# A change to a kernel

A Trainium2 kernel in raw Bass. Each change is traced through the code before it is run; then its result is given, and at the end why.

## The inputs

From the reference program:

~~~python
kernel_name = 'mk_macaron_d1_jaxref_r8_4f4652'
~~~

The reference program's inputs, by name, type and shape:

~~~text
L0_attn_x: float32 [4, 256, 256]
L0_attn_Wr: float32 [256, 256]
L0_attn_Wk: float32 [256, 256]
L0_attn_Wv: float32 [256, 256]
L0_attn_Wg: float32 [256, 256]
L0_attn_Wo: float32 [256, 256]
L0_attn_time_decay: float32 [16, 16]
L0_attn_time_first: float32 [16, 16]
L0_attn_tm_k: float32 [256]
L0_attn_tm_v: float32 [256]
L0_attn_tm_r: float32 [256]
L0_attn_tm_g: float32 [256]
L0_attn_ln_w: float32 [256]
L0_attn_ln_b: float32 [256]
L0_ffn_gate_weight: float32 [16, 256]
L0_ffn_e_score_correction_bias: float32 [16]
L0_ffn_gate_proj: float32 [16, 176, 256]
L0_ffn_up_proj: float32 [16, 176, 256]
L0_ffn_down_proj: float32 [16, 256, 176]
L0_ffn_shared_gate_w: float32 [352, 256]
L0_ffn_shared_up_w: float32 [352, 256]
L0_ffn_shared_down_w: float32 [256, 352]
~~~

## The kernel

This version passes the check below. Parts that the changes do not touch are left out, as marked.

~~~python
from contextlib import ExitStack
import concourse.bass as bass
import numpy as np
from concourse import mybir
F32 = mybir.dt.float32
F32R = mybir.dt.float32r
ALU = mybir.AluOpType
ACT = mybir.ActivationFunctionType
AX_X = mybir.AxisListType.X
P = 128
BATCH, SEQ, C = 4, 256, 256
TOKENS = BATCH * SEQ
HALVES = 2
N = TOKENS // HALVES
HB = BATCH // HALVES
K = C // P
HEADS, D = 16, 16
E, I, GROUPS, TOP_GROUPS, TOP_K, N_SHARED = 16, 176, 4, 2, 6, 2
ROUTE_SCALE = 2.5
EPS = 1e-5
SHARED_TILES = -(-I * N_SHARED // P)
EXPERT_TILES = E * I // P
TILES = SHARED_TILES + EXPERT_TILES
PASSES = 2 * HALVES
STEPS = PASSES * TILES
WCOLS = 2 * K * P + C
# ... lines 27 to 34 stand in the diff
C_PAR = C_RSTG + TT * GROUPS
# ... lines 36 to 50 stand in the diff
    with ctx:
        def sb(name, shape, dt=F32):
            return ctx.enter_context(nc.sbuf_tensor(name, shape, dt))
        def pb(name, shape):
            return ctx.enter_context(nc.psum_tensor(name, shape, F32))
# ... lines 56 to 70 stand in the diff
        eps = sb("eps", [P, 1])
        lam = sb("lam", [P, K])
        decay = sb("decay", [P, K])
        decay_t = sb("decay_t", [P, K, N])
# ... lines 75 to 81 left out
        w_hi = sb("w_hi", [P, WR, WCOLS], F32R)
        w_lo = sb("w_lo", [P, WR, WCOLS], F32R)
        hf = sb("hf", [P, K, N])
        h_hi = sb("h_hi", [P, 2, K, N], F32R)
        h_lo = sb("h_lo", [P, 2, K, N], F32R)
        sil = sb("sil", [P, BR, N])
        inter = sb("inter", [P, BR, N])
        in_hi = sb("in_hi", [P, BR, N], F32R)
# ... lines 90 to 96 stand in the diff
        pair = sb("pair", [P, 2, TT * GROUPS, 2])
        g4 = sb("g4", [P, 8, TT, GROUPS])
        g1 = sb("g1", [P, 8, TT])
        rt = sb("rt", [P, 5, TT, E])
# ... lines 101 to 103 left out
        ha = sb("ha", [P, K, N])
        xx = sb("xx", [P, K, N])
        xm = sb("xm", [P, 2, K, N])
        xm_hi = sb("xm_hi", [P, 2, K, N], F32R)
        xm_lo = sb("xm_lo", [P, 2, K, N], F32R)
        proj = {m: sb(f"{m}_t", [P, K, N]) for m in MIX}
        v_hi, v_lo = xm_hi[:, 0], xm_lo[:, 0]
# ... lines 111 to 116 stand in the diff
        G = pb("G", [P, N])
        U = pb("U", [P, N])
        CB = pb("CB", [P, N])
        O = pb("O", [P, N])
        A = [pb("A0", [P, N]), pb("A1", [P, N])]
        c_loaded, aw_loaded, sel_loaded = sem("c_loaded"), sem("aw_loaded"), sem("sel_loaded")
        x_loaded = [sem(f"x_loaded{half}") for half in range(HALVES)]
        w_loaded = [sem(f"w_loaded{i}") for i in range(RAW)]
        eps_set, lam_done, decay_done, dt_set, dt_done = (
# ... lines 126 to 133 stand in the diff
        sil_done, up_done, scaled_done = sem("sil_done"), sem("up_done"), sem("scaled_done")
        in_hi_done, in_lo_done, ffn_added = sem("in_hi_done"), sem("in_lo_done"), sem("ffn_added")
        logits_done, tanh_done, route_step, comb_done, comb_tr, comb_t_done = (
            sem(n) for n in ("logits_done", "tanh_done", "route_step", "comb_done", "comb_tr", "comb_t_done"))
        xx_done, xm_done, xm_hi_done, xm_lo_done, proj_mm, proj_out = (
# ... lines 139 to 146 stand in the diff
        block = ctx.enter_context(nc.Block())
        def half_x(half):
            return x[:, :, half * N:(half + 1) * N]
        def over_k(ap):
            return ap.unsqueeze(1).broadcast_to([P, K, N])
        def experts_before(s):
# ... lines 153 to 163 stand in the diff
            for s in range(STEPS):
                if s >= RAW:
                    sp.wait_ge(w_lo_done, s - RAW + 1)
                sp.dma_start(w_raw[:, s % RAW, :], w_d[s % TILES]).then_inc(w_loaded[s % RAW], 16)
# ... lines 168 to 176 left out
        def _(pool):
# ... lines 178 to 185 left out
            def split_w(s):
                pool.wait_ge(w_loaded[s % RAW], 16 * (s // RAW + 1))
                pool.wait_ge(w_hi_done, s + 1)
                if s >= WR:
# ... lines 190 to 204 stand in the diff
            act.wait_ge(c_loaded, 16)
            td = cst[:, C_PAR:C_PAR + K]
            nc.scalar.activation(lam[:], td, ACT.Exp).then_inc(lam_done, 1)
# ... lines 208 to 222 stand in the diff
                    act.wait_ge(u_done, (p - 1) * TILES)
                nc.scalar.copy(h_hi[:, p % 2], hf[:]).then_inc(h_hi_done, 1)
            def route(p):
                act.wait_ge(logits_done, p + 1)
                if p:
                    act.wait_ge(comb_done, p)
                nc.scalar.activation(score[:], A[0][:, 0:TT * E].rearrange("p (t e) -> p t e", t=TT),
                                     ACT.Tanh, scale=0.5).then_inc(tanh_done, 1)
            def route_out(p):
                act.wait_ge(comb_tr, p + 1)
                if p >= 2:
                    act.wait_ge(cb_done, (p - 1) * EXPERT_TILES)
                nc.scalar.copy(comb_t[:, p % 2], A[1][0:2 * E, :]).then_inc(comb_t_done, 1)
# ... lines 236 to 253 left out
            def mix_high(a, m):
                i = len(MIX) * a + m
                act.wait_ge(xm_done, 2 * (i + 1))
                if i >= 2:
                    act.wait_ge(proj_mm, K * (i - 1))
                if m < 2 and a:
                    act.wait_ge(vb_done, UNITS * a)
                    act.wait_ge(wo_mm, K * a)
                nc.scalar.copy(xm_hi[:, m % 2], xm[:, m % 2]).then_inc(xm_hi_done, 1)
            def project_out(a, m):
                for k in range(K):
                    i = K * (len(MIX) * a + m) + k
                    act.wait_ge(proj_mm, i + 1)
                    if a:
                        act.wait_ge(o_gated, K)
                    func = ACT.Tanh if MIX[m] == "g" else ACT.Copy
                    nc.scalar.activation(proj[MIX[m]][:, k, :], A[k][:], func,
                                         scale=0.5 if MIX[m] == "g" else 1.0).then_inc(proj_out, 1)
# ... lines 272 to 279 stand in the diff
                    act.wait_ge(wo_mm, K * a + k + 1)
# ... lines 281 to 329 stand in the diff
            def link(ins):
# ... lines 331 to 360 stand in the diff
                nc.vector.tensor_tensor(h_lo[:, p % 2], hf[:], h_hi[:, p % 2].bitcast(F32),
                                        ALU.subtract).then_inc(h_lo_done, 1)
            def top(values, thr, k, resets, out, t1, t2, cnt):
# ... lines 364 to 368 left out
                link(nc.vector.tensor_reduce(cnt, out, AX_X, ALU.add))
                link(nc.vector.tensor_scalar(cnt, cnt, -1.0, float(k), ALU.mult, ALU.add))
                link(nc.vector.tensor_tensor_scan(t2.rearrange(flat), resets, t1.rearrange(flat), 0.0,
                                                  ALU.mult, ALU.add))
# ... lines 373 to 380 stand in the diff
                by_two = choice[:].rearrange("p t (g a b) -> p (t g) a b", g=GROUPS, b=2)
                link(nc.vector.tensor_tensor(pair[:, 0], by_two[:, :, :, 0], by_two[:, :, :, 1], ALU.max))
# ... lines 383 to 391 left out
                hi1, lo1, hi2, lo2, thr, cnt = (g1[:, i] for i in range(6))
# ... lines 393 to 396 left out
                link(nc.vector.tensor_tensor(lo1, lo1, lo2, ALU.max))
# ... lines 398 to 403 stand in the diff
                                             choice[:].rearrange("p t (g i) -> p (t g) i", g=GROUPS),
                                             in_group, ALU.mult))
                for tt in range(TT):
# ... lines 407 to 413 stand in the diff
                link(nc.vector.reciprocal(g1[:, 6], cnt))
                link(nc.vector.tensor_tensor(rt[:, 3], rt[:, 4],
                                             g1[:, 6].unsqueeze(2).broadcast_to([P, TT, E]), ALU.mult))
                link(nc.vector.tensor_scalar(rt[:, 4], rt[:, 3], ROUTE_SCALE, None, ALU.mult))
# ... lines 418 to 438 left out
            def shift(a):
# ... lines 440 to 442 left out
                nc.vector.tensor_tensor(x4[:, :, 1:SEQ], h4[:, :, 0:SEQ - 1], h4[:, :, 1:SEQ],
                                        ALU.subtract).then_inc(xx_done, 1)
                nc.vector.tensor_tensor(x4[:, :, 0:1], h4[:, :, 1:2], h4[:, :, 0:1],
                                        ALU.subtract).then_inc(xx_done, 1)
            def mix(a, m):
# ... lines 448 to 453 stand in the diff
                    dve.wait_ge(og_lo_done, a)
                for k in range(K):
# ... lines 456 to 465 stand in the diff
                                        ALU.add).then_inc(gate_sig, 1)
                for k in range(K):
# ... lines 468 to 478 stand in the diff
                                            ALU.mult).then_inc(diag_v, 1)
            def add_diag(a, k):
                i = K * a + k
                dve.wait_ge(red_done, UNITS * a + D * (k + 1))
                dve.wait_ge(diag_v, i + 1)
                nc.vector.tensor_tensor(ysb[:, k, :], O[:], ha[:, k, :], ALU.add).then_inc(o_added, 1)
                dve.wait_ge(o_added, i + 1)
# ... lines 486 to 513 stand in the diff
                                            ALU.mult, ALU.add).then_inc(z_step, 1)
                dve.wait_ge(z_step, K * (a + 1))
                for k in range(K):
                    xk = x[:, k, a * N:(a + 1) * N]
                    nc.vector.tensor_tensor(xk, xk, ha[:, k, :], ALU.add).then_inc(att_added, 1)
            dve.wait_ge(c_loaded, 16)
            dve.wait_ge(decay_done, 1)
            dve.wait_ge(dt_set, 2)
# ... lines 522 to 533 stand in the diff
                    if t == AT_SPLIT:
# ... lines 535 to 577 stand in the diff
            def three(out, w_h, w_l, m_h, m_l, first, last):
# ... lines 579 to 588 stand in the diff
                mm.then_inc(ln_var, 1)
            def logits(p):
                pe.wait_ge(ln_h, NORM[f"f{p}"] + 1)
                for tt in range(TT):
                    for k in range(K):
                        mm = nc.tensor.matmul(A[0][:, tt * E:(tt + 1) * E], hf[:, k, tt * P:(tt + 1) * P],
# ... lines 595 to 620 stand in the diff
                    return
                if t == SHARED_TILES:
                    pe.wait_ge(comb_t_done, p + 1)
# ... lines 624 to 627 left out
            def down(s):
# ... lines 629 to 633 left out
                for c in range(K):
                    at = 2 * K * P + c * P
                    mm = three(Y[:, c, :], w_hi[:, s % WR, at:at + P], w_lo[:, s % WR, at:at + P],
                               in_hi[:, s % BR, :], in_lo[:, s % BR, :], t == 0, t == TILES - 1)
                mm.then_inc(down_done, 1)
            def project(a, m):
                i = len(MIX) * a + m
                pe.wait_ge(xm_hi_done, i + 1)
                pe.wait_ge(xm_lo_done, i + 1)
                for c in range(K):
                    if m:
                        pe.wait_ge(proj_out, K * (i - 1) + c + 1)
                    for k in range(K):
                        cols = slice(c * P, (c + 1) * P)
                        mm = three(A[c][:], aw_hi[:, m, k, cols], aw_lo[:, m, k, cols],
                                   xm_hi[:, m % 2, k, :], xm_lo[:, m % 2, k, :], k == 0, k == K - 1)
                    mm.then_inc(proj_mm, 1)
            def diag(a):
                pe.wait_ge(ruk_done, K * (a + 1))
                for k in range(K):
                    pe.wait_ge(proj_out, K * len(MIX) * (a + 1))
                    nc.tensor.matmul(A[k][:], head_ones, xx[:, k, :], start=True, stop=True).then_inc(diag_mm, 1)
            def spread_v(a, n):
                i = UNITS * a + n
# ... lines 658 to 676 stand in the diff
                pe.wait_ge(kv_done, UNITS * (a + 1))
                for c in range(K):
                    for k in range(K):
                        cols = slice(c * P, (c + 1) * P)
                        mm = three(A[c][:], aw_hi[:, 4, k, cols], aw_lo[:, 4, k, cols],
                                   og_hi[:, k, :], og_lo[:, k, :], k == 0, k == K - 1)
# ... lines 683 to 754 stand in the diff
    exp = (np.arange(2 * E) % E)[:, None] == unit_expert[None, :]
    return c, sel, exp.astype(np.float32).reshape(2 * E, EXPERT_TILES, P)
# ... lines 757 to 769 left out
    c, sel, exp = constants()
# ... lines 771 to 785 left out
~~~

## The check

Each version is built for the chip and then run in the instruction-level simulator with its race detector on. The run must end, and the outputs must be finite and agree with the reference within bounds. A version can fail by a data race, a semaphore race, a deadlock, NaN or inf, wrong values, a read of memory that it has not written, or a refusal by the build. The simulator fills memory that was never written with NaN and refuses most reads of bytes that still belong to an earlier tile. The race detector takes semaphore waits and drains, with what follows from them, as order. Queue order serves between TensorE's matmuls and transposes, except in the row-tile case below; on another engine it does not order a compute instruction's write after an earlier compute instruction's read, whatever the distance. It also counts as data races, when nothing orders them, two engines on one PSUM bank and 32-partition quadrant, reads included; two matmuls from different row tiles of one tiling mode into one bank and quadrant; and two Pool instructions in which different Q7 cores both read or both write the same 16 partitions, the cores being counted from each operand's start partition. A wait on an engine's compute instruction covers its earlier compute instructions. Most reads of SBUF or PSUM bytes last written under another tensor's name are refused, padding included.

## Change 1, to the kernel above

~~~diff
--- before.py
+++ after.py
@@ -27,8 +27,7 @@
 TT = N // P
 UNITS = K * D
 RAW, WR, BR, PR = 3, 3, 2, 3
-C_ONES, C_HEAD, C_IDENT, C_RED = 0, P, 2 * P, 3 * P
-C_GATE = C_RED + D * P
+C_ONES, C_HEAD, C_IDENT, C_GATE = 0, P, 2 * P, 3 * P
 C_BIAS = C_GATE + K * E
 C_RSTE = C_BIAS + E
 C_RSTG = C_RSTE + TT * E
@@ -36,15 +35,20 @@
 PARAMS = ("time_decay", "time_first", "tm_v", "tm_k", "tm_r", "tm_g", "ln_w", "ln_b")
 C_END = C_PAR + K * len(PARAMS)
 MIX = ("v", "k", "r", "g")
-AT_SPLIT = 6
-AT_LN_NEXT, AT_ROUTE_NEXT = 12, 13
-AT_ATT_LN, AT_PROJ = 1, 2
-AT_UNITS, UNITS_PER_STEP = 6, 3
-AT_POST = AT_UNITS + -(-(UNITS + 2) // UNITS_PER_STEP)
-AT_OUT_LN = AT_POST + 1
-AT_FFN_LN = AT_OUT_LN + 1
-AT_ROUTE = AT_FFN_LN + 1
-assert AT_ROUTE < TILES
+AT_SPLIT, AT_NORM_B = 5, 8
+AT_NORM_A, AT_MIX, AT_PREP, AT_UNITS = 1, 3, 6, 7
+SLOTS_PER_STEP, SCAN_LAG, READ_LAG, SUM_LAG = 3, 1, 2, 4
+SLOTS = UNITS + SUM_LAG
+AT_OUT = AT_UNITS + -(-SLOTS // SLOTS_PER_STEP)
+AT_NORM_O, AT_NORM_F = AT_OUT + 1, AT_OUT + 3
+assert AT_NORM_F + 2 < TILES
+def route_part(s, part):
+    for p, first in ((1, AT_NORM_B + 2), (2, TILES + AT_NORM_F + 2), (3, 2 * TILES + AT_NORM_F + 2)):
+        if s == first + part:
+            return p
+    if s == part:
+        return 0
+    return None
 NORM = {"f0": 0, "f1": 1, "a0": 2, "o0": 3, "f2": 4, "a1": 5, "o1": 6, "f3": 7}
 def macaron(nc, x_d, w_d, aw_d, c_d, sel_d, exp_d, out_d):
     ctx = ExitStack()
@@ -56,15 +60,13 @@
         def sem(name):
             return ctx.enter_context(nc.semaphore(name))
         cst = sb("cst", [P, C_END])
-        sel_j = sb("sel_j", [P, D, P], F32R)
+        sel_j = sb("sel_j", [P, 2, D, P], F32R)
         sel_e = sb("sel_e", [2 * E, EXPERT_TILES, P], F32R)
         ones_c = cst[:, C_ONES:C_ONES + P]
         head_ones = cst[:, C_HEAD:C_HEAD + P]
         ident = cst[:, C_IDENT:C_IDENT + P]
         gate_t = cst[:, C_GATE:C_GATE + K * E].rearrange("p (k e) -> p k e", k=K)
         bias = cst[:, C_BIAS:C_BIAS + E]
-        def red_j(j):
-            return cst[:, C_RED + j * P:C_RED + (j + 1) * P]
         def par(name, k):
             at = C_PAR + K * PARAMS.index(name) + k
             return cst[:, at:at + 1]
@@ -90,7 +92,9 @@
         in_lo = sb("in_lo", [P, BR, N], F32R)
         xc = sb("xc", [P, K, N])
         sq = sb("sq", [P, K, N])
-        sd = sb("sd", [P, N])
+        var_t = sb("var_t", [P, N // 32, 32])
+        sd = sb("sd", [P, N // 32])
+        rsd = sb("rsd", [P, N // 32])
         rstd = sb("rstd", [P, N])
         score = sb("score", [P, TT, E])
         choice = sb("choice", [P, TT, E])
@@ -111,6 +115,7 @@
         kv = early[:, 0:2 * N].rearrange("p (r t) -> p r t", r=2)
         state = sb("state", [P, 2, N + 1])
         rs = early[:, 2 * N:].rearrange("p (r t) -> p r t", r=PR)
+        rs_hi, rs_lo = xm_hi[:, 1], xm_lo[:, 1]
         og, og_hi, og_lo = xm[:, 1], xm_hi[:, 1], xm_lo[:, 1]
         ysb = xm[:, 0]
         Y = pb("Y", [P, K, N])
@@ -126,8 +131,9 @@
             sem("eps_set"), sem("lam_done"), sem("decay_done"), sem("dt_set"), sem("dt_done"))
         state0_set = sem("state0_set")
         aw_hi_done, aw_lo_done = sem("aw_hi_done"), sem("aw_lo_done")
-        ln_mean, ln_xc, ln_sq, ln_var, ln_sd, ln_rstd, ln_h = (
-            sem(n) for n in ("ln_mean", "ln_xc", "ln_sq", "ln_var", "ln_sd", "ln_rstd", "ln_h"))
+        ln_mean, ln_xc, ln_sq, ln_var, ln_turned, ln_sd, ln_rsd, ln_rstd, ln_h = (
+            sem(n) for n in ("ln_mean", "ln_xc", "ln_sq", "ln_var", "ln_turned", "ln_sd", "ln_rsd",
+                             "ln_rstd", "ln_h"))
         h_hi_done, h_lo_done = sem("h_hi_done"), sem("h_lo_done")
         w_hi_done, w_lo_done = sem("w_hi_done"), sem("w_lo_done")
         g_done, u_done, cb_done, down_done = sem("g_done"), sem("u_done"), sem("cb_done"), sem("down_done")
@@ -139,8 +145,9 @@
             sem(n) for n in ("xx_done", "xm_done", "xm_hi_done", "xm_lo_done", "proj_mm", "proj_out"))
         gate_sig, ruk_done, r_masked, v_hi_done, v_lo_done, diag_mm, diag_v = (
             sem(n) for n in ("gate_sig", "ruk_done", "r_masked", "v_hi_done", "v_lo_done", "diag_mm", "diag_v"))
-        vb_done, kv_done, scan_done, rs_done, red_done, o_added, o_gated = (
-            sem(n) for n in ("vb_done", "kv_done", "scan_done", "rs_done", "red_done", "o_added", "o_gated"))
+        vb_done, kv_done, scan_done, rs_done, rs_hi_done, rs_lo_done, red_done, o_added, o_gated = (
+            sem(n) for n in ("vb_done", "kv_done", "scan_done", "rs_done", "rs_hi_done", "rs_lo_done",
+                             "red_done", "o_added", "o_gated"))
         og_hi_done, og_lo_done, wo_mm, y_out, z_step, att_added = (
             sem(n) for n in ("og_hi_done", "og_lo_done", "wo_mm", "y_out", "z_step", "att_added"))
         out_stored = sem("out_stored")
@@ -153,11 +160,11 @@
             return s // TILES * EXPERT_TILES + max(0, s % TILES - SHARED_TILES)
         def is_expert(s):
             return s % TILES >= SHARED_TILES
-        def units_of(p, t):
-            if p not in (1, 2) or not AT_UNITS <= t < AT_POST:
-                return range(0)
-            first = (t - AT_UNITS) * UNITS_PER_STEP
-            return range(first, min(first + UNITS_PER_STEP, UNITS + 2))
+        def slots_of(p, t):
+            if p not in (1, 2) or not AT_UNITS <= t < AT_OUT:
+                return ()
+            first = (t - AT_UNITS) * SLOTS_PER_STEP
+            return tuple(n for n in range(first, first + SLOTS_PER_STEP) if n < SLOTS)
         @block.sync
         def _(sp):
             sp.dma_start(half_x(0), x_d[:, :, 0:N]).then_inc(x_loaded[0], 16)
@@ -190,15 +197,57 @@
                     pool.wait_ge(down_done, s - WR + 1)
                 nc.gpsimd.tensor_tensor(w_lo[:, s % WR, :], w_raw[:, s % RAW, :],
                                         w_hi[:, s % WR, :].bitcast(F32), ALU.subtract).then_inc(w_lo_done, 1)
+            def mix_low(a, m):
+                i = len(MIX) * a + m
+                pool.wait_ge(xm_done, 2 * (i + 1))
+                pool.wait_ge(xm_hi_done, i + 1)
+                if i >= 2:
+                    pool.wait_ge(proj_mm, K * (i - 1))
+                if m < 2 and a:
+                    pool.wait_ge(vb_done, UNITS * a)
+                    pool.wait_ge(wo_mm, K * a)
+                nc.gpsimd.tensor_tensor(xm_lo[:, m % 2], xm[:, m % 2], xm_hi[:, m % 2].bitcast(F32),
+                                        ALU.subtract).then_inc(xm_lo_done, 1)
+            def v_low(a):
+                pool.wait_ge(v_hi_done, a + 1)
+                pool.wait_ge(proj_mm, K * len(MIX) * (a + 1))
+                nc.gpsimd.tensor_tensor(v_lo, proj["v"][:], v_hi.bitcast(F32), ALU.subtract).then_inc(v_lo_done, 1)
+            def slot(a, n):
+                n -= READ_LAG
+                if not 0 <= n < UNITS:
+                    return
+                i = UNITS * a + n
+                pool.wait_ge(rs_hi_done, i + 1)
+                if n >= 2:
+                    pool.wait_ge(red_done, i - 1)
+                nc.gpsimd.tensor_tensor(rs_lo[:, n % 2, :], rs[:, i % PR, :], rs_hi[:, n % 2, :].bitcast(F32),
+                                        ALU.subtract).then_inc(rs_lo_done, 1)
+            def og_low(a):
+                pool.wait_ge(og_hi_done, a + 1)
+                nc.gpsimd.tensor_tensor(og_lo, og, og_hi.bitcast(F32), ALU.subtract).then_inc(og_lo_done, 1)
             split_w(0)
             for s in range(STEPS):
-                if s + 1 < STEPS:
-                    split_w(s + 1)
+                p, t = divmod(s, TILES)
+                a, slots = p - 1, slots_of(p, t)
+                for n in slots[:1]:
+                    slot(a, n)
                 pool.wait_ge(in_hi_done, s + 1)
                 if s >= BR:
                     pool.wait_ge(down_done, s - BR + 1)
                 nc.gpsimd.tensor_tensor(in_lo[:, s % BR, :], inter[:, s % BR, :],
                                         in_hi[:, s % BR, :].bitcast(F32), ALU.subtract).then_inc(in_lo_done, 1)
+                if s + 1 < STEPS:
+                    split_w(s + 1)
+                for n in slots[1:]:
+                    slot(a, n)
+                if p in (1, 2):
+                    if AT_MIX <= t < AT_MIX + 2:
+                        for m in (2 * (t - AT_MIX), 2 * (t - AT_MIX) + 1):
+                            mix_low(a, m)
+                    if t == AT_PREP:
+                        v_low(a)
+                    if t == AT_OUT - 1:
+                        og_low(a)
         @block.scalar
         def _(act):
             act.dma_start(cst[:], c_d).then_inc(c_loaded, 16)
@@ -208,15 +257,16 @@
             act.wait_ge(lam_done, 1)
             nc.scalar.activation(decay[:], lam[:], ACT.Exp, scale=-1.0).then_inc(decay_done, 1)
             act.wait_ge(eps_set, 1)
-            def norm(n):
+            def norm_squares(n):
                 act.wait_ge(ln_xc, n + 1)
                 if n:
                     act.wait_ge(ln_var, n)
                 nc.scalar.activation(sq[:], xc[:], ACT.Square).then_inc(ln_sq, 1)
-                act.wait_ge(ln_var, n + 1)
+            def norm_root(n):
+                act.wait_ge(ln_turned, n + 1)
                 if n:
-                    act.wait_ge(ln_rstd, n)
-                nc.scalar.activation(sd[:], A[1][:], ACT.Sqrt, bias=eps[:, 0:1]).then_inc(ln_sd, 1)
+                    act.wait_ge(ln_rsd, n)
+                nc.scalar.activation(sd[:], var_t[:, :, 0], ACT.Sqrt, bias=eps[:, 0:1]).then_inc(ln_sd, 1)
             def h_high(p):
                 act.wait_ge(ln_h, NORM[f"f{p}"] + 1)
                 if p >= 2:
@@ -272,8 +322,18 @@
             def v_high(a):
                 act.wait_ge(proj_mm, K * len(MIX) * (a + 1))
                 nc.scalar.copy(v_hi, proj["v"][:]).then_inc(v_hi_done, 1)
+            def slot(a, n):
+                n -= READ_LAG
+                if not 0 <= n < UNITS:
+                    return
+                i = UNITS * a + n
+                act.wait_ge(rs_done, i + 1)
+                if n >= 2:
+                    act.wait_ge(red_done, i - 1)
+                nc.scalar.copy(rs_hi[:, n % 2, :], rs[:, i % PR, :]).then_inc(rs_hi_done, 1)
             def og_high(a):
                 act.wait_ge(o_gated, K * (a + 1))
+                act.wait_ge(red_done, UNITS * (a + 1))
                 nc.scalar.copy(og_hi, og).then_inc(og_hi_done, 1)
             def y_copy(a):
                 for k in range(K):
@@ -281,49 +341,61 @@
                     if a:
                         act.wait_ge(ln_xc, NORM["o0"] + 1)
                     nc.scalar.copy(ysb[:, k, :], A[k][:]).then_inc(y_out, 1)
-            norm(0)
+            norm_squares(0)
+            norm_root(0)
             h_high(0)
             w_high(0)
             route(0)
             for s in range(STEPS):
                 p, t = divmod(s, TILES)
+                a, slots = p - 1, slots_of(p, t)
                 if s + 1 < STEPS:
                     w_high(s + 1)
                 tile(s)
+                for n in slots[:1]:
+                    slot(a, n)
+                if (q := route_part(s, 3)) is not None:
+                    route_out(q)
                 tile_high(s)
-                if s == 0:
-                    route_out(0)
+                for n in slots[1:]:
+                    slot(a, n)
                 if p == 0:
                     if t == AT_SPLIT:
                         act.wait_ge(aw_loaded, 16)
                         nc.scalar.copy(aw_hi[:], aw_raw).then_inc(aw_hi_done, 1)
-                    if t == AT_LN_NEXT:
-                        norm(NORM["f1"])
+                    if t == AT_NORM_B:
+                        norm_squares(NORM["f1"])
+                    if t == AT_NORM_B + 1:
+                        norm_root(NORM["f1"])
                         h_high(1)
-                    if t == AT_ROUTE_NEXT:
-                        route(1)
-                        route_out(1)
                 if p in (1, 2):
-                    a = p - 1
-                    if t == AT_ATT_LN:
-                        norm(NORM[f"a{a}"])
-                    if AT_PROJ <= t < AT_PROJ + len(MIX):
-                        m = t - AT_PROJ
-                        mix_high(a, m)
-                        project_out(a, m)
-                        if m == len(MIX) - 1:
-                            v_high(a)
-                    if t == AT_POST:
+                    if t == AT_NORM_A:
+                        norm_squares(NORM[f"a{a}"])
+                    if t == AT_NORM_A + 1:
+                        norm_root(NORM[f"a{a}"])
+                    if AT_MIX <= t < AT_MIX + 2:
+                        for m in (2 * (t - AT_MIX), 2 * (t - AT_MIX) + 1):
+                            mix_high(a, m)
+                    if AT_MIX < t <= AT_MIX + 2:
+                        for m in (2 * (t - AT_MIX) - 2, 2 * (t - AT_MIX) - 1):
+                            project_out(a, m)
+                    if t == AT_PREP:
+                        v_high(a)
+                    if t == AT_OUT - 1:
                         og_high(a)
+                    if t == AT_OUT:
                         y_copy(a)
-                    if t == AT_OUT_LN:
-                        norm(NORM[f"o{a}"])
-                    if t == AT_FFN_LN:
-                        norm(NORM[f"f{p + 1}"])
+                    if t == AT_NORM_O:
+                        norm_squares(NORM[f"o{a}"])
+                    if t == AT_NORM_O + 1:
+                        norm_root(NORM[f"o{a}"])
+                    if t == AT_NORM_F:
+                        norm_squares(NORM[f"f{p + 1}"])
+                    if t == AT_NORM_F + 1:
+                        norm_root(NORM[f"f{p + 1}"])
                         h_high(p + 1)
-                    if t == AT_ROUTE:
-                        route(p + 1)
-                        route_out(p + 1)
+                if s and (q := route_part(s, 0)) is not None:
+                    route(q)
         @block.vector
         def _(dve):
             steps = [0]
@@ -331,30 +403,41 @@
                 steps[0] += 1
                 ins.then_inc(route_step, 1)
                 dve.wait_ge(route_step, steps[0])
-            def norm(n, src, dst):
+            def norm_center(n, src):
                 dve.wait_ge(ln_mean, n + 1)
                 if n:
                     dve.wait_ge(ln_sq, n)
                     dve.wait_ge(ln_h, n)
                 nc.vector.tensor_tensor(xc[:], src, over_k(A[0][:]), ALU.subtract).then_inc(ln_xc, 1)
+            def norm_scale(n, dst):
+                dve.wait_ge(ln_var, n + 1)
+                if n:
+                    dve.wait_ge(ln_sd, n)
+                nc.vector.transpose(var_t[:].rearrange("p a b -> p (a b)"), A[1][:]).then_inc(ln_turned, 1)
                 dve.wait_ge(ln_sd, n + 1)
-                nc.vector.reciprocal(rstd[:], sd[:]).then_inc(ln_rstd, 1)
+                if n:
+                    dve.wait_ge(ln_rstd, n)
+                nc.vector.reciprocal(rsd[:], sd[:]).then_inc(ln_rsd, 1)
+                dve.wait_ge(ln_rsd, n + 1)
+                if n:
+                    dve.wait_ge(ln_h, n)
+                nc.vector.transpose(rstd[:].rearrange("p (a b) -> p a b", b=32),
+                                    rsd[:].unsqueeze(2).broadcast_to([P, N // 32, 32])).then_inc(ln_rstd, 1)
                 dve.wait_ge(ln_rstd, n + 1)
                 dve.wait_ge(ln_xc, n + 1)
-                dve.wait_ge(ln_sq, n + 1)
                 nc.vector.tensor_tensor(dst, xc[:], over_k(rstd[:]), ALU.mult).then_inc(ln_h, 1)
-            def ffn_norm(p):
+            def ffn_center(p):
+                if p < 2:
+                    dve.wait_ge(x_loaded[p], 16)
+                else:
+                    dve.wait_ge(att_added, K * (p - 1))
+                norm_center(NORM[f"f{p}"], half_x(p % HALVES))
+            def ffn_scale(p):
                 if p:
                     dve.wait_ge(logits_done, p)
                     dve.wait_ge(h_hi_done, p)
                     dve.wait_ge(h_lo_done, p)
-                if p == 0:
-                    dve.wait_ge(x_loaded[0], 16)
-                elif p == 1:
-                    dve.wait_ge(x_loaded[1], 16)
-                else:
-                    dve.wait_ge(att_added, K * (p - 1))
-                norm(NORM[f"f{p}"], half_x(p % HALVES), hf[:])
+                norm_scale(NORM[f"f{p}"], hf[:])
                 dve.wait_ge(h_hi_done, p + 1)
                 if p >= 2:
                     dve.wait_ge(u_done, (p - 1) * TILES)
@@ -373,8 +456,10 @@
                 link(nc.vector.tensor_tensor(t2, t2, cnt.unsqueeze(2).broadcast_to([P, TT, n]), ALU.is_le))
                 link(nc.vector.tensor_tensor(t1, t1, t2, ALU.mult))
                 link(nc.vector.tensor_tensor(out, out, t1, ALU.add))
-            def route(p):
+            def choose_groups(p):
                 dve.wait_ge(tanh_done, p + 1)
+                if p:
+                    dve.wait_ge(comb_done, p)
                 link(nc.vector.tensor_scalar(score[:], score[:], 0.5, 0.5, ALU.mult, ALU.add))
                 link(nc.vector.tensor_tensor(choice[:], score[:], bias.unsqueeze(1).broadcast_to([P, TT, E]),
                                              ALU.add))
@@ -398,6 +483,7 @@
                 link(nc.vector.tensor_tensor(hi1, hi1, hi2, ALU.min))
                 link(nc.vector.tensor_tensor(thr, hi1, lo1, ALU.max))
                 top(gs, thr, TOP_GROUPS, cst[:, C_RSTG:C_RSTG + TT * GROUPS], g4[:, 4], g4[:, 5], g4[:, 6], cnt)
+            def choose_experts(p):
                 in_group = g4[:, 4].rearrange("p t g -> p (t g)").unsqueeze(2).broadcast_to(
                     [P, TT * GROUPS, E // GROUPS])
                 link(nc.vector.tensor_tensor(rt[:, 0].rearrange("p t (g i) -> p (t g) i", g=GROUPS),
@@ -407,7 +493,9 @@
                     ins = nc.vector.max(out=top8[:, tt, :], in_=rt[:, 0, tt, :])
                     link(ins)
                 top(rt[:, 0], top8[:, :, TOP_K - 1], TOP_K, cst[:, C_RSTE:C_RSTE + TT * E],
-                    rt[:, 1], rt[:, 2], rt[:, 3], cnt)
+                    rt[:, 1], rt[:, 2], rt[:, 3], g1[:, 5])
+            def weigh_experts(p):
+                cnt = g1[:, 5]
                 link(nc.vector.tensor_tensor(rt[:, 4], rt[:, 1], score[:], ALU.mult))
                 link(nc.vector.tensor_reduce(cnt, rt[:, 4], AX_X, ALU.add))
                 link(nc.vector.tensor_scalar(cnt, cnt, 1e-20, None, ALU.add))
@@ -448,6 +536,7 @@
                 i = len(MIX) * a + m
                 dve.wait_ge(xx_done, 2 * (a + 1))
                 if i >= 2:
+                    dve.wait_ge(xm_hi_done, i - 1)
                     dve.wait_ge(xm_lo_done, i - 1)
                 if m == 1 and a:
                     dve.wait_ge(og_hi_done, a)
@@ -456,10 +545,6 @@
                     nc.vector.scalar_tensor_tensor(
                         out=xm[:, m % 2, k, :], in0=xx[:, k, :], scalar=par(f"tm_{MIX[m]}", k),
                         in1=ha[:, k, :], op0=ALU.mult, op1=ALU.add).then_inc(xm_done, 1)
-                dve.wait_ge(xm_hi_done, i + 1)
-                dve.wait_ge(xm_done, 2 * (i + 1))
-                nc.vector.tensor_tensor(xm_lo[:, m % 2], xm[:, m % 2], xm_hi[:, m % 2].bitcast(F32),
-                                        ALU.subtract).then_inc(xm_lo_done, 1)
             def before_units(a):
                 dve.wait_ge(proj_out, K * len(MIX) * (a + 1))
                 nc.vector.tensor_scalar(proj["g"][:], proj["g"][:], 0.5, 0.5, ALU.mult,
@@ -468,11 +553,10 @@
                     nc.vector.scalar_tensor_tensor(
                         out=xx[:, k, :], in0=proj["r"][:, k, :], scalar=par("time_first", k),
                         in1=proj["k"][:, k, :], op0=ALU.mult, op1=ALU.mult).then_inc(ruk_done, 1)
-                dve.wait_ge(v_hi_done, a + 1)
-                nc.vector.tensor_tensor(v_lo, proj["v"][:], v_hi.bitcast(F32), ALU.subtract).then_inc(v_lo_done, 1)
                 dve.wait_ge(ruk_done, K * (a + 1))
                 nc.vector.memset(proj["r"][:].rearrange("p k (b t) -> p (k b) t", t=SEQ)[:, :, 0:1],
                                  0.0).then_inc(r_masked, 1)
+            def own_value(a):
                 for k in range(K):
                     dve.wait_ge(diag_mm, K * a + k + 1)
                     nc.vector.tensor_tensor(ha[:, k, :], A[k][:], proj["v"][:, k, :],
@@ -486,28 +570,40 @@
                 dve.wait_ge(gate_sig, a + 1)
                 nc.vector.tensor_tensor(og[:, k, :], ysb[:, k, :], proj["g"][:, k, :],
                                         ALU.mult).then_inc(o_gated, 1)
-            def unit(a, n):
+            def read_state(a, n):
                 i = UNITS * a + n
-                k, j = divmod(n, D)
+                dve.wait_ge(scan_done, i + 1)
+                dve.wait_ge(r_masked, a + 1)
+                if i >= PR:
+                    dve.wait_ge(rs_hi_done, i - PR + 1)
+                    dve.wait_ge(rs_lo_done, i - PR + 1)
+                nc.vector.tensor_tensor(rs[:, i % PR, :], proj["r"][:, n // D, :], state[:, i % 2, 0:N],
+                                        ALU.mult).then_inc(rs_done, 1)
+            def scan(a, n):
+                i = UNITS * a + n
+                dve.wait_ge(kv_done, i + 1)
+                if i >= 2:
+                    dve.wait_ge(rs_done, i - 1)
+                nc.vector.tensor_tensor_scan(state[:, i % 2, 1:N + 1], decay_t[:, n // D, :], kv[:, i % 2, :],
+                                             0.0, ALU.mult, ALU.add).then_inc(scan_done, 1)
+            def outer(a, n):
+                i = UNITS * a + n
                 dve.wait_ge(vb_done, i + 1)
                 if i >= 2:
                     dve.wait_ge(scan_done, i - 1)
-                nc.vector.tensor_tensor(kv[:, i % 2, :], proj["k"][:, k, :], A[n % 2][:],
+                nc.vector.tensor_tensor(kv[:, i % 2, :], proj["k"][:, n // D, :], A[n % 2][:],
                                         ALU.mult).then_inc(kv_done, 1)
-                dve.wait_ge(kv_done, i + 1)
-                if i >= 2:
-                    dve.wait_ge(rs_done, i - 1)
-                nc.vector.tensor_tensor_scan(state[:, i % 2, 1:N + 1], decay_t[:, k, :], kv[:, i % 2, :],
-                                             0.0, ALU.mult, ALU.add).then_inc(scan_done, 1)
-                dve.wait_ge(scan_done, i + 1)
-                dve.wait_ge(r_masked, a + 1)
-                if i >= PR:
-                    dve.wait_ge(red_done, i - PR + 1)
-                nc.vector.tensor_tensor(rs[:, i % PR, :], proj["r"][:, k, :], state[:, i % 2, 0:N],
-                                        ALU.mult).then_inc(rs_done, 1)
-            def out_norm(a):
-                dve.wait_ge(y_out, K * (a + 1))
-                norm(NORM[f"o{a}"], ysb, xx[:])
+            def slot(a, n):
+                if 0 <= n - READ_LAG < UNITS:
+                    read_state(a, n - READ_LAG)
+                if 0 <= n - SCAN_LAG < UNITS:
+                    scan(a, n - SCAN_LAG)
+                if n < UNITS:
+                    outer(a, n)
+                if n == D - 1 + SUM_LAG:
+                    add_diag(a, 0)
+            def out_scale(a):
+                norm_scale(NORM[f"o{a}"], xx[:])
                 dve.wait_ge(ln_h, NORM[f"o{a}"] + 1)
                 for k in range(K):
                     nc.vector.tensor_scalar(ha[:, k, :], xx[:, k, :], par("ln_w", k), par("ln_b", k),
@@ -522,12 +618,16 @@
             for k in range(K):
                 nc.vector.tensor_scalar(decay_t[:, k, :], decay_t[:, k, :], decay[:, k:k + 1], None,
                                         ALU.mult).then_inc(dt_done, 1)
-            ffn_norm(0)
+            ffn_center(0)
+            ffn_scale(0)
             for s in range(STEPS):
                 p, t = divmod(s, TILES)
+                a, slots = p - 1, slots_of(p, t)
+                for n in slots[:1]:
+                    slot(a, n)
                 tile(s)
-                if s == 0:
-                    route(0)
+                for n in slots[1:]:
+                    slot(a, n)
                 if t == 0 and p:
                     add_ffn(p - 1)
                 if p == 0:
@@ -535,43 +635,44 @@
                         dve.wait_ge(aw_hi_done, 1)
                         nc.vector.tensor_tensor(aw_lo[:], aw_raw, aw_hi[:].bitcast(F32),
                                                 ALU.subtract).then_inc(aw_lo_done, 1)
-                    if t == AT_LN_NEXT:
-                        ffn_norm(1)
-                    if t == AT_ROUTE_NEXT:
-                        route(1)
+                    if t == AT_NORM_B:
+                        ffn_center(1)
+                    if t == AT_NORM_B + 1:
+                        ffn_scale(1)
                 if p in (1, 2):
-                    a = p - 1
-                    if t == AT_ATT_LN:
+                    if t == AT_NORM_A:
                         dve.wait_ge(ffn_added, a + 1)
+                        norm_center(NORM[f"a{a}"], half_x(a))
+                    if t == AT_NORM_A + 1:
                         if a:
-                            dve.wait_ge(z_step, K * a)
-                        norm(NORM[f"a{a}"], half_x(a), ha[:])
-                        if a:
-                            dve.wait_ge(z_step, K * a)
+                            dve.wait_ge(att_added, K * a)
+                        norm_scale(NORM[f"a{a}"], ha[:])
                         shift(a)
-                    if AT_PROJ <= t < AT_PROJ + len(MIX):
-                        mix(a, t - AT_PROJ)
-                    if t == AT_UNITS:
+                    if AT_MIX <= t < AT_MIX + 2:
+                        for m in (2 * (t - AT_MIX), 2 * (t - AT_MIX) + 1):
+                            mix(a, m)
+                    if t == AT_PREP - 1:
                         dve.wait_ge(dt_done, K)
                         dve.wait_ge(state0_set, 1)
+                        dve.wait_ge(aw_hi_done, 1)
+                        dve.wait_ge(aw_lo_done, 1)
                         before_units(a)
-                    for n in units_of(p, t):
-                        if n < UNITS:
-                            unit(a, n)
-                        if n == D + 1:
-                            add_diag(a, 0)
-                    if t == AT_POST:
+                    if t == AT_PREP:
+                        own_value(a)
+                    if t == AT_OUT - 1:
                         add_diag(a, 1)
-                        dve.wait_ge(og_hi_done, a + 1)
-                        dve.wait_ge(o_gated, K * (a + 1))
-                        nc.vector.tensor_tensor(og_lo, og, og_hi.bitcast(F32),
-                                                ALU.subtract).then_inc(og_lo_done, 1)
-                    if t == AT_OUT_LN:
-                        out_norm(a)
-                    if t == AT_FFN_LN:
-                        ffn_norm(p + 1)
-                    if t == AT_ROUTE:
-                        route(p + 1)
+                    if t == AT_NORM_O:
+                        dve.wait_ge(y_out, K * (a + 1))
+                        norm_center(NORM[f"o{a}"], ysb)
+                    if t == AT_NORM_O + 1:
+                        out_scale(a)
+                    if t == AT_NORM_F:
+                        ffn_center(p + 1)
+                    if t == AT_NORM_F + 1:
+                        ffn_scale(p + 1)
+                for part, work in enumerate((choose_groups, choose_experts, weigh_experts)):
+                    if (q := route_part(s, part)) is not None:
+                        work(q)
             add_ffn(PASSES - 1)
         @block.tensor
         def _(pe):
@@ -579,10 +680,11 @@
                 nc.tensor.matmul(out, w_h, m_h, start=first, stop=False)
                 nc.tensor.matmul(out, w_l, m_h, start=False, stop=False)
                 return nc.tensor.matmul(out, w_h, m_l, start=False, stop=last)
-            def norm(n, src):
+            def norm_mean(n, src):
                 for k in range(K):
                     mm = nc.tensor.matmul(A[0][:], ones_c, src[:, k, :], start=(k == 0), stop=(k == K - 1))
                 mm.then_inc(ln_mean, 1)
+            def norm_var(n):
                 pe.wait_ge(ln_sq, n + 1)
                 for k in range(K):
                     mm = nc.tensor.matmul(A[1][:], ones_c, sq[:, k, :], start=(k == 0), stop=(k == K - 1))
@@ -595,26 +697,26 @@
                                               gate_t[:, k, :], start=(k == 0), stop=(k == K - 1))
                 mm.then_inc(logits_done, 1)
             def turn_comb(p):
-                pe.wait_ge(ln_sd, NORM[f"f{p}"] + 1)
+                pe.wait_ge(ln_turned, NORM[f"f{p}"] + 1)
                 pe.wait_ge(comb_done, p + 1)
                 for tt in range(TT):
                     mm = nc.tensor.transpose(A[1][0:2 * E, tt * P:(tt + 1) * P],
                                              comb2[:, tt].rearrange("p h e -> p (h e)").bitcast(F32), ident)
                 mm.then_inc(comb_tr, 1)
-            def gate_up(s):
+            def gate_up(s, gu):
                 p = s // TILES
+                bank, done, free = ((G, g_done, sil_done), (U, u_done, up_done))[gu]
                 pe.wait_ge(w_lo_done, s + 1)
                 if s % TILES == 0:
                     pe.wait_ge(h_hi_done, p + 1)
                     pe.wait_ge(h_lo_done, p + 1)
-                for gu, (bank, done, free) in enumerate(((G, g_done, sil_done), (U, u_done, up_done))):
-                    if s:
-                        pe.wait_ge(free, s)
-                    for k in range(K):
-                        at = (gu * K + k) * P
-                        mm = three(bank[:], w_hi[:, s % WR, at:at + P], w_lo[:, s % WR, at:at + P],
-                                   h_hi[:, p % 2, k, :], h_lo[:, p % 2, k, :], k == 0, k == K - 1)
-                    mm.then_inc(done, 1)
+                if s:
+                    pe.wait_ge(free, s)
+                for k in range(K):
+                    at = (gu * K + k) * P
+                    mm = three(bank[:], w_hi[:, s % WR, at:at + P], w_lo[:, s % WR, at:at + P],
+                               h_hi[:, p % 2, k, :], h_lo[:, p % 2, k, :], k == 0, k == K - 1)
+                mm.then_inc(done, 1)
             def spread_comb(s):
                 p, t = divmod(s, TILES)
                 if t < SHARED_TILES:
@@ -658,19 +760,28 @@
                 k, j = divmod(n, D)
                 if n < 2:
                     pe.wait_ge(diag_v, K * (a + 1))
+                    pe.wait_ge(v_hi_done, a + 1)
+                    pe.wait_ge(v_lo_done, a + 1)
                 else:
                     pe.wait_ge(kv_done, i - 1)
-                nc.tensor.matmul(A[n % 2][:], sel_j[:, j, :], v_hi[:, k, :], start=True, stop=False)
-                nc.tensor.matmul(A[n % 2][:], sel_j[:, j, :], v_lo[:, k, :], start=False,
+                nc.tensor.matmul(A[n % 2][:], sel_j[:, 0, j, :], v_hi[:, k, :], start=True, stop=False)
+                nc.tensor.matmul(A[n % 2][:], sel_j[:, 0, j, :], v_lo[:, k, :], start=False,
                                  stop=True).then_inc(vb_done, 1)
-            def reduce(a, n):
+            def sum_rows(a, n):
                 i = UNITS * a + n
                 k, j = divmod(n, D)
-                pe.wait_ge(rs_done, i + 1)
+                pe.wait_ge(rs_hi_done, i + 1)
+                pe.wait_ge(rs_lo_done, i + 1)
                 if j == 0 and K * a + k:
                     pe.wait_ge(o_added, K * a + k)
-                nc.tensor.matmul(O[:], red_j(j), rs[:, i % PR, :], start=(j == 0),
+                nc.tensor.matmul(O[:], sel_j[:, 1, j, :], rs_hi[:, n % 2, :], start=(j == 0), stop=False)
+                nc.tensor.matmul(O[:], sel_j[:, 1, j, :], rs_lo[:, n % 2, :], start=False,
                                  stop=(j == D - 1)).then_inc(red_done, 1)
+            def slot(a, n):
+                if n < UNITS:
+                    spread_v(a, n)
+                if 0 <= n - SUM_LAG < UNITS:
+                    sum_rows(a, n - SUM_LAG)
             def out_project(a):
                 pe.wait_ge(og_hi_done, a + 1)
                 pe.wait_ge(og_lo_done, a + 1)
@@ -683,72 +794,78 @@
                     mm.then_inc(wo_mm, 1)
             pe.wait_ge(c_loaded, 16)
             pe.wait_ge(x_loaded[0], 16)
-            norm(0, half_x(0))
+            norm_mean(0, half_x(0))
+            norm_var(0)
             logits(0)
             pe.wait_ge(sel_loaded, 32)
             for s in range(STEPS + 1):
                 p, t = divmod(s, TILES)
+                a, slots = p - 1, slots_of(p, t)
                 if s < STEPS:
-                    gate_up(s)
-                    if s == 1:
-                        turn_comb(0)
+                    gate_up(s, 0)
+                    for n in slots[:1]:
+                        slot(a, n)
+                    gate_up(s, 1)
+                    if (q := route_part(s, 3)) is not None:
+                        turn_comb(q)
                     spread_comb(s)
+                for n in slots[1:2]:
+                    slot(a, n)
                 if s:
                     down(s - 1)
+                for n in slots[2:]:
+                    slot(a, n)
                 if s == STEPS:
                     break
                 if p == 0:
-                    if t == AT_LN_NEXT:
+                    if t == AT_NORM_B:
                         pe.wait_ge(x_loaded[1], 16)
                         pe.wait_ge(tanh_done, 1)
+                        norm_mean(NORM["f1"], half_x(1))
+                    if t == AT_NORM_B + 1:
                         pe.wait_ge(comb_t_done, 1)
-                        norm(NORM["f1"], half_x(1))
-                    if t == AT_ROUTE_NEXT:
-                        logits(1)
-                        turn_comb(1)
+                        norm_var(NORM["f1"])
                 if p in (1, 2):
-                    a = p - 1
-                    if t == AT_ATT_LN:
+                    if t == AT_NORM_A:
                         pe.wait_ge(ffn_added, a + 1)
-                        pe.wait_ge(tanh_done, p + a)
-                        pe.wait_ge(comb_t_done, p + a)
-                        norm(NORM[f"a{a}"], half_x(a))
-                    if AT_PROJ <= t < AT_PROJ + len(MIX):
-                        if t == AT_PROJ:
-                            pe.wait_ge(ln_sd, NORM[f"a{a}"] + 1)
+                        pe.wait_ge(tanh_done, p + 1)
+                        norm_mean(NORM[f"a{a}"], half_x(a))
+                    if t == AT_NORM_A + 1:
+                        pe.wait_ge(comb_t_done, p + 1)
+                        norm_var(NORM[f"a{a}"])
+                    if AT_MIX < t <= AT_MIX + 2:
+                        if t == AT_MIX + 1:
+                            pe.wait_ge(ln_turned, NORM[f"a{a}"] + 1)
                             pe.wait_ge(aw_lo_done, 1)
-                        project(a, t - AT_PROJ)
-                    if t == AT_UNITS:
+                        for m in (2 * (t - AT_MIX) - 2, 2 * (t - AT_MIX) - 1):
+                            project(a, m)
+                    if t == AT_PREP:
                         diag(a)
-                        pe.wait_ge(v_hi_done, a + 1)
-                        pe.wait_ge(v_lo_done, a + 1)
-                    for n in units_of(p, t):
-                        if n < UNITS:
-                            spread_v(a, n)
-                        if n >= 2:
-                            reduce(a, n - 2)
-                    if t == AT_POST:
+                    if t == AT_OUT:
                         out_project(a)
-                    if t == AT_OUT_LN:
+                    if t == AT_NORM_O:
                         pe.wait_ge(y_out, K * (a + 1))
-                        norm(NORM[f"o{a}"], ysb)
-                    if t == AT_FFN_LN:
-                        pe.wait_ge(ln_sd, NORM[f"o{a}"] + 1)
+                        norm_mean(NORM[f"o{a}"], ysb)
+                    if t == AT_NORM_O + 1:
+                        norm_var(NORM[f"o{a}"])
+                    if t == AT_NORM_F:
                         pe.wait_ge(att_added, K * (a + 1))
-                        norm(NORM[f"f{p + 1}"], half_x((p + 1) % HALVES))
-                    if t == AT_ROUTE:
-                        logits(p + 1)
-                        turn_comb(p + 1)
+                        norm_mean(NORM[f"f{p + 1}"], half_x((p + 1) % HALVES))
+                    if t == AT_NORM_F + 1:
+                        pe.wait_ge(ln_turned, NORM[f"o{a}"] + 1)
+                        norm_var(NORM[f"f{p + 1}"])
+                if s and (q := route_part(s, 0)) is not None:
+                    logits(q)
 def constants():
     c = np.zeros((P, C_END), np.float32)
     c[:, C_ONES:C_ONES + P] = 1.0 / C
     head = np.arange(P) // D
     c[:, C_HEAD:C_HEAD + P] = head[:, None] == head[None, :]
     c[:, C_IDENT:C_IDENT + P] = np.eye(P)
-    sel = np.zeros((P, D, P), np.float32)
+    sel = np.zeros((P, 2, D, P), np.float32)
     for j in range(D):
-        sel[:, j, :] = (head[:, None] == head[None, :]) & (np.arange(P) % D == j)[:, None]
-        c[:, C_RED + j * P:C_RED + (j + 1) * P] = sel[:, j, :].T
+        sel[:, 0, j, :] = (head[:, None] == head[None, :]) & (np.arange(P) % D == j)[:, None]
+        sel[:, 1, j, :] = sel[:, 0, j, :].T
     c[:, C_RSTE:C_RSTE + TT * E] = np.arange(TT * E) % E != 0
     c[:, C_RSTG:C_RSTG + TT * GROUPS] = np.arange(TT * GROUPS) % GROUPS != 0
     unit_expert = np.arange(E * I) // I
~~~

### Trace

1. The hunks, in order.
   - Constants: C_RED is removed and the AT_* marks move. SLOTS = 36 and route_part are new.
   - Tensors: sel_j becomes [P,2,D,P], red_j goes, var_t is added, sd shrinks to [P,16], rsd is added, and rs_hi/rs_lo are views of xm_hi/xm_lo half 1.
   - Semaphores: ln_turned, ln_rsd, rs_hi_done, rs_lo_done.
   - slots_of replaces units_of.
   - Pool gains mix_low, v_low, slot and og_low, and split_w(s+1) moves after in_lo.
   - ACT: norm is split in two, slot is added, and the step schedule is rewritten.
   - DVE: norm is split with two transposes, routing has three parts, unit is split into read_state/scan/outer, and the subtractions move to Pool.
   - PE: norm is split, gate_up runs per bank, sum_rows uses hi/lo, and the schedule is rewritten.
   - constants(): sel has two halves.

2. Numbers. N = 512, K = 2, UNITS = 32, SHARED_TILES = 3, EXPERT_TILES = 22, TILES = 25. AT_OUT = 7 + 12 = 19, AT_NORM_O = 20, AT_NORM_F = 22. The assertion reads 24 < 25 and holds. AT_MIX = 3, AT_PREP = 6.

3. Space. cst loses 16·128·4 = 8192 bytes per partition and sel_j gains 8192. var_t adds 2048, sd falls from 2048 to 64, and rsd adds 64. Growth is 128 bytes, and the total cannot be formed from the printed lines.

4. Norm arithmetic. A[1] holds the variance identically on all partitions. After the 32×32 block transpose, var_t[32q+i, b, j] is the variance of token 32b+i, and sd and rsd keep that order. Transposing the broadcast rsd gives rstd[32q+i, 32b+j] = r(32b+j), which is right. The Trainium skill (VectorE, three transpose paths) describes exactly such independent 32×32 blocks into SBUF.

5. Are the norm buffers ordered? var_t waits `ln_sd, n`, sd waits `ln_rsd, n`, rsd waits `ln_rstd, n`, and rstd waits `ln_h, n`. xc waits `ln_sq, n` and `ln_h, n`. The dropped ln_sq wait follows from `dve.wait_ge(ln_var, n + 1)`, since norm_var waits ln_sq. These close.

6. Route schedule. For p = 0 the parts run at s = 0..3, and spread_comb(3) waits comb_t_done 1. PE turns the comb at s = 3 before spread_comb, and ACT runs route_out before tile_high(3). For p = 1 the steps are 10..13, for p = 2 they are 49..52, and for p = 3 they are 74..77. First use is at s = 53 and s = 78. Norm a1 writes A[0] at s = 51 after tanh_done 3, and A[1] at s = 52 after comb_t_done 3. No cycle appears here.

7. Norm f1 in pass 0. PE runs the mean at s = 8 and the variance at s = 9. ACT runs the squares at s = 8 and the root at s = 9. DVE centres at 8 and scales at 9. Each wait is met by an earlier item on the other queue. Pass 0 therefore shows no block.

8. Pass 1, t = 1 and 2. Norm a0: PE waits ffn_added 1, from add_ffn(0) at t = 0, then tanh_done 2 and comb_t_done 2, both met by s = 13. DVE then scales into ha and shifts.

9. Pass 1, t = 3 (a = 0). DVE mix(0), mix(1) bring xm_done to 4. ACT runs mix_high(0) and mix_high(1) with i = 0, 1, so there is no proj_mm wait, and xm_hi_done = 2. Pool mix_low(0), (1) bring xm_lo_done to 2. PE has no projection, because `AT_MIX < t` is false, and ACT has no project_out. At the end proj_mm = 0 and proj_out = 0.

10. Pass 1, t = 4. DVE mix(2) and mix(3) wait xm_hi_done and xm_lo_done 1 and 2, which are met, so xm_done reaches 8. ACT's order comes from two blocks: first `if AT_MIX <= t < AT_MIX + 2` with `mix_high(a, m)` for m = 2, 3, then `if AT_MIX < t <= AT_MIX + 2` with `project_out(a, m)` for m = 0, 1. PE at t = 4 runs project(0), project(1).

11. Can mix_high(2) finish? It waits `proj_mm, K * (i - 1)` = 2·1 = 2. project(0) has m = 0, so it skips the proj_out wait. Its two c turns each increment proj_mm, giving 2. mix_high(2) goes on.

12. Can mix_high(3) finish? With i = 3 it waits proj_mm ≥ 2·2 = 4, so both c turns of project(1) must end. project(1), c = 0, executes `if m: pe.wait_ge(proj_out, K * (i - 1) + c + 1)` = 2·0 + 0 + 1 = 1. Only project_out increments proj_out. Its first call, project_out(0, 0), stands on ACT after mix_high(3) in the same step.

13. Does anything else raise either count? proj_mm is incremented only by `mm.then_inc(proj_mm, 1)` in project, and proj_out only by the activation in project_out. ACT's waits sit in its own stream, so the later project_out cannot overtake the blocked wait. ACT holds at proj_mm = 2 needing 4, and PE holds at proj_out = 0 needing 1. This is a closed cycle. In the earlier schedule project_out(m) followed mix_high(m) in each step: mix_high(3) came after project_out(0..2), so the same waits had been satisfied.

14. Could the a = 0 waits be weaker by a miscount? MIX has four names, i = len(MIX)·0 + m = m, and K = 256/128 = 2. proj_mm rises once per c, since the increment is outside the k loop. The counts stand. Pool's mix_low(3) would wait for proj_mm 4 as well, and DVE would block later at before_units on proj_out 8.

15. Remaining places, briefly.
   - Slots: rs_hi slot n%2 waits `red_done, i - 1`, rs waits rs_hi_done and rs_lo_done i−2, kv waits scan_done, and state waits rs_done.
   - Slot 19 gives add_diag(0) red_done 16 before slot 20's `o_added` wait, so no cycle arises there.
   - og_hi over rs_hi is closed by `act.wait_ge(red_done, UNITS * (a + 1))`.
   - og_lo follows og_hi_done, which carries that order on to Pool.
   - before_units overwrites xx after proj_out 8, which covers mix's reads through xm_hi_done and proj_mm.

16. Weighing. No race or illegal operand was found on the way to pass 1, t = 4. The ACT and PE cycle there does not depend on timing: mix_high(3) needs project(1), and project(1) needs project_out(0), queued behind mix_high(3). The forecast is a deadlock at s = 29.

Verdict before the run: it deadlocks (chance of passing: 3 in 100).

### Result

The version deadlocked.

~~~text
DeadlockException: Deadlock detected!
simulate(): machine quiescent with 34 timeline(s) still parked — deadlock:
  core 0 I-121: parked on SemWait { wait: SyncWait { sync_type: semaphore, id: 128, ant_name: Some("w_lo_done"), wait_mode: sem_ge_imm, wait_value: Some(32), wait_reg: None }, receive_overhead_ns: 0 }
  core 0 I-1507: parked on SemWait { wait: SyncWait { sync_type: semaphore, id: 149, ant_name: Some("proj_mm"), wait_mode: sem_ge_imm, wait_value: Some(4), wait_reg: None }, receive_overhead_ns: 8 }
  core 0 I-2904: parked on SemWait { wait: SyncWait { sync_type: semaphore, id: 133, ant_name: Some("sil_done"), wait_mode: sem_ge_imm, wait_value: Some(31), wait_reg: None }, receive_overhead_ns: 11 }
  core 0 I-487: parked on SemWait { wait: SyncWait { sync_type: semaphore, id: 147, ant_name: Some("xm_hi_done"), wait_mode: sem_ge_imm, wait_value: Some(4), wait_reg: None }, receive_overhead_ns: 8 }
  core 0 I-5288: parked on SemWait { wait: SyncWait { sync_type: semaphore, id: 150, ant_name: Some("proj_out"), wait_mode: sem_ge_imm, wait_value: Some(1), wait_reg: None }, receive_overhead_ns: 29 }
[cut]
~~~

## Trying a fix

Steps 12 and 13 found it: I-1507, parked on `proj_mm` 4, fits `mix_high(0, 3)`; I-5288, on `proj_out` 1, fits `project(0, 1)`; I-487, on `xm_hi_done` 4, fits Pool's `mix_low(0, 3)`. The message is cut. ACT must drain the previous pair before rounding the next.

~~~diff
--- before.py
+++ after.py
@@ -374,10 +374,10 @@
                     if t == AT_NORM_A + 1:
                         norm_root(NORM[f"a{a}"])
+                    if AT_MIX < t <= AT_MIX + 2:
+                        for m in (2 * (t - AT_MIX) - 2, 2 * (t - AT_MIX) - 1):
+                            project_out(a, m)
                     if AT_MIX <= t < AT_MIX + 2:
                         for m in (2 * (t - AT_MIX), 2 * (t - AT_MIX) + 1):
                             mix_high(a, m)
-                    if AT_MIX < t <= AT_MIX + 2:
-                        for m in (2 * (t - AT_MIX) - 2, 2 * (t - AT_MIX) - 1):
-                            project_out(a, m)
                     if t == AT_PREP:
                         v_high(a)
~~~

At t = 4 `project_out` 0 and 1 need only products of operands rounded at t = 3; they raise `proj_out` to 4 and follow `proj_mm` 4, so `mix_high` 2 and 3 then pass. At t = 5 projections 2 and 3 run. No wait, count or byte changes. The remaining risk is a second fault in the units, output projection or later routing, which this deadlock hid; their printed waits were followed and appear closed. Chance of passing: 80 in 100.

The patched version passed the check.

The run confirms that the reordered ACT blocks end the deadlock and that the slot, norm and routing work behind it passes too; the patched version was not run on a chip. The patch cures the fault and keeps the change's two-per-step schedule. It gives up one overlap: `mix_high(a, 2)`, which of the projections waits only for `project(a, 0)`, now also follows `project_out(a, 1)`, and so `project(a, 1)`. The try's sentence "ACT must drain the previous pair before rounding the next" asks for more than the cycle needs: `project_out(a, 0)` ahead of `mix_high(a, 3)` is enough to break it (not run).

## Why change 1 failed

The deciding rule comes from the code: a wait blocks everything later in its engine's stream, so a drain queued behind a wait that depends on it never runs. Before the change each step handled one m, with `project_out(a, m)` right after `mix_high(a, m)`, and that order protected the same waits. A chip would hang too (not run). The Trainium skill's page on debugging hangs lists an unsatisfiable set of semaphore waits as a cause.

The trace in hindsight. The trace's forecast was right, and steps 10 to 13 decided it.

Step 14 is false in two places:
- "DVE would block later at before_units on proj_out 8". `tile(s)` comes before `before_units` at s = 30, and the message shows a wait on `sil_done` 31, likely DVE's, so DVE stops there first. The body of `tile` is not printed.
- "Pool's mix_low(3) would wait for proj_mm 4 as well". Its earlier `pool.wait_ge(xm_hi_done, i + 1)` = 4 is never met, and the message shows that wait.

Neither touches the cause.

To carry over. When a schedule handles two items of a pipeline per step instead of one, write out each engine's order for one step. Check that no wait precedes, in the same queue, an instruction that another engine needs, directly or through further waits, in order to satisfy it.
